# A change to a kernel

A Trainium2 kernel in raw Bass. Each change is traced through the code before it is run; then its result is given, and at the end why.

## The inputs

From the reference program:

~~~python
kernel_name = 'mk_gnn_resnorm_d2_gnn_r16_3ba587'
~~~

The reference program's inputs, by name, type and shape:

~~~text
x: float32 [625, 512]
src: int32 [20625]
dst: int32 [20625]
edge_type_2: int32 [20625]
L0_gnn_W: float32 [512, 512]
L0_gnn_b: float32 [512]
L0_gnn_gamma: float32 [512]
L0_gnn_beta: float32 [512]
L1_gnn_basis1: float32 [30, 512, 512]
L1_gnn_att1: float32 [2, 30]
L1_gnn_gate_w1: float32 [2, 512, 1]
L1_gnn_root1: float32 [512, 512]
L1_gnn_bias1: float32 [512]
L1_gnn_basis2: float32 [30, 512, 512]
L1_gnn_att2: float32 [2, 30]
L1_gnn_gate_w2: float32 [2, 512, 1]
L1_gnn_root2: float32 [512, 512]
L1_gnn_bias2: float32 [512]
~~~

## The kernel

This version passes the check below. Parts that the changes do not touch are left out, as marked.

~~~python
import itertools
from contextlib import ExitStack
import numpy as np
import concourse.bass as bass
from concourse import mybir
F32 = mybir.dt.float32
F32R = mybir.dt.float32r
F16 = mybir.dt.float16
BF16 = mybir.dt.bfloat16
U16 = mybir.dt.uint16
I32 = mybir.dt.int32
ALU = mybir.AluOpType
ACT = mybir.ActivationFunctionType
AX = mybir.AxisListType
P = 128
N = 625
D = 512
E = 20625
NB = 30
R = 2
PC = 125
NC = N // PC
KC = D // P
N2 = N + 1
HALF = ((0, 320), (320, N2 - 320))
T = -(-E // P)
G = 6
NG = T // G
SG = 3
NW = T // SG
W = 16
WIN = R * W
BW = N - 1 + W
ROWS = T // 2
V_GATE, V_BIAS1, V_B, V_GAMMA, V_BETA, NV = 0, 2 * R, 2 * R + 1, 2 * R + 2, 2 * R + 3, 2 * R + 4
assert T == NG * G and T == 2 * ROWS and G == 2 * SG
KB = 16
MB = D // KB
CH = 8
SUB = 4
JB = MB // CH
BG = P // KB
RING = 4
OH = 3 * G
KEYS = NC * WIN
PLACES = PC + PC % 2
WBLK = 6
EPS = 1e-5
WIDE = PC // 16 * 16
SWAPPED = [i ^ 1 for i in range(32)]
FAR = 1024.0
ROUNDING = 1.5 * 2.0 ** 23
def gnn_block(nc, x, src, dst, etype, W0, b0, gamma, beta,
              basis1, att1, gate1, root1, bias1, basis2, att2, gate2, root2, bias2, out):
    ctx = ExitStack()
    def sem(name):
        return ctx.enter_context(nc.semaphore(name))
    def sb(name, shape, dt, scope=ctx):
        return scope.enter_context(nc.sbuf_tensor(name, shape, dt))
    def share(*phases):
        def length(tensors):
            return sum(int(np.prod(shape[1:])) * (2 if dt in (F16, BF16, U16) else 4) for _, shape, dt in tensors)
# ... lines 63 to 74 left out
    with ctx:
# ... lines 76 to 97 left out
        B, edgeT, key, key2, base_b, beyond, vec_rows_q, hlT = (
            reg_x[n] for n in ("B", "edgeT", "key", "key2", "base_b", "beyond", "vec_rows_q", "hlT"))
# ... lines 100 to 105 left out
        xT, z, AT, dinv_b, diag, x_sum, zg = (
            reg_z[n] for n in ("xT", "z", "AT", "dinv_b", "diag", "x_sum", "zg"))
# ... lines 108 to 110 left out
        w0T, hf, root1_lo, root1_hi, root2_raw, root2_lo, root2_hi = (
            reg_q[n] for n in ("w0T", "hf", "root1_lo", "root1_hi", "root2_raw", "root2_lo", "root2_hi"))
        xs = sb("xs", [PC, NC, D], F32)
# ... lines 114 to 131 left out
        S = sb("S", [P, 2, 2, SUB, KB, R], F32)
# ... lines 133 to 140 left out
        bn = sb("bn", [P, 4, KC], F32)
        lst = sb("lst", [PC, NC, 6], F32)
        lag = sb("lag", [PC, NC, 2], F32)
        lrs = sb("lrs", [PC, NC], F32)
        lnm = sb("lnm", [PC, 2, NC], F32)
        gate = sb("gate", [PC, 2, NC, R], F32)
        psM = ctx.enter_context(nc.psum_tensor("psM", [P, 4, 512], F32))
        psE = ctx.enter_context(nc.psum_tensor("psE", [P, 2, 512], F32))
        psW = ctx.enter_context(nc.psum_tensor("psW", [P, 2, 512], F32))
# ... lines 150 to 170 left out
        vchain = sem("vchain")
# ... lines 172 to 178 left out
        xw_ready = sem("xw_ready")
        at_ready, dinv_ready, dinv_b_ready = sem("at_ready"), sem("dinv_ready"), sem("dinv_b_ready")
        at_sum, at_from_sum = sem("at_sum"), sem("at_from_sum")
        z_hi, z_ready = sem("z_hi"), sem("z_ready")
        deg_ready, diag_ready = sem("deg_ready"), sem("diag_ready")
        var_ready, rstd_ready = sem("var_ready"), sem("rstd_ready")
        bn_ready, gelu_done = sem("bn_ready"), sem("gelu_done")
        bb_ready = sem("bb_ready")
        x1_ready = sem("x1_ready")
        t_hi, t_ready = sem("t_hi"), sem("t_ready")
        root_hi, root_ready = sem("root_hi"), sem("root_ready")
        x1_turned = sem("x1_turned")
        gw_ready = sem("gw_ready")
        gate1_in, gate_q_ready, gate_dots = sem("gate1_in"), sem("gate_q_ready"), sem("gate_dots")
        gate_rows_ready, gate_ready = sem("gate_rows_ready"), sem("gate_ready")
        zg_hi, zg_ready = sem("zg_hi"), sem("zg_ready")
        h_sum = sem("h_sum")
        o_ready, out_done = sem("o_ready"), sem("out_done")
        x_pe = {}
        uses, releaser = {}, []
        AHEAD_OF_ATT = 2
        def use(name, by):
            uses[name] = len(releaser)
            releaser.append(by)
        use("dst", "act")
# ... lines 204 to 217 left out
        NBB = -(-NC * R * NC // 4)
        BB_STEPS = [[]] + [[b for b in (2 * i, 2 * i + 1) if b < NBB] for i in range(2 * KC - 1)]
# ... lines 220 to 230 left out
        ROWS_AT = {(0, 0): 0, (1, 0): 1}
        GATE_AT = {(0, 0): 0, (1, 0): 1}
        GATED = (range(0, HALF[0][1] // PC), range(HALF[0][1] // PC, NC))
# ... lines 234 to 247 left out
        def bank(name):
            return psM[:, uses[name] % 4, :]
        def wait_full(eng, name):
            eng.wait_ge(main_full, uses[name] + 1)
        def release(ins, name, by):
            assert releaser[uses[name]] == by
            ins.then_inc(free_act if by == "act" else free_dve, 1)
        def wait_free(pe, name):
            before = uses[name] - 4
            if before >= 0:
                by = releaser[before]
                pe.wait_ge(free_act if by == "act" else free_dve, releaser[:before + 1].count(by))
        def natural(ap):
            return ap.rearrange("p (k m) -> p m k", k=2 * KB)
        def in_q(ap):
            return ap.rearrange("p (m k) -> p m k", k=2 * KB)
        def q_as_natural(ap):
            return ap.rearrange("p (m k) -> p k m", k=2 * KB)
        def as_natural(ap):
            return ap.rearrange("p (k m) -> p k m", k=2 * KB)
        def bases(q):
            first = min(BG * q, NB - BG)
            return slice(first, first + BG)
        def own(q):
            return BG * q - bases(q).start
        SUMMED = (1, 2, 3)
        AT_ORDER = (1, 0, 2, 3, 4)
        def at_sums(c):
            at = SUMMED.index(c) * BW
            return oh_key[0:PC].rearrange("p t k -> p (t k)").bitcast(U16)[:, at:at + N2]
        def wait_at(eng, c):
            if c in SUMMED:
                eng.wait_ge(at_from_sum, SUMMED.index(c) + 1)
            else:
                eng.wait_ge(at_ready, [a for a in range(NC) if a not in SUMMED].index(c) + 1)
        FIRST_IN = 23
        def turned_from(i):
            what, c = turned[i]
            n = slice(c * PC, (c + 1) * PC)
            if what == "xT":
                return xT[:, :, n], bank(turned[i])[:, 0:KC * PC].rearrange("p (k n) -> p k n", k=KC)
            return w0T[:, c, :], bank(turned[i])
        def w_block(L, kc):
            b = L * KC + kc
            return w03[:, b % WBLK] if b % WBLK < 4 else w45[:, b % WBLK - 4]
        def w_full(pp, r):
            b = pp % WBLK
            return (w03_full[:, b] if b < 4 else w45_full[:, b - 4])[:, r, 1, :]
        def w_free(eng, pp):
            if pp == WBLK - 2:
                eng.wait_ge(adj_used, T)
            elif pp == WBLK - 1:
                eng.wait_ge(root_ready, KC)
            elif pp >= WBLK:
                eng.wait_ge(main_full, uses[("Z", 0, NC - 1, R - 1)] + 1)
        TURN_AT = {0: (AHEAD_OF_ATT,), 1: (AHEAD_OF_ATT + 1, NC - 1), 2: (NC, NC + 1), 3: (NC + 2, NC + 3)}
        XW_AT = (0, 0, 0, 0, 0, 1, 1, 2, 2, 3, 5, 5, 6, 8, 9, 9, 11, 11, 12, 13, 13, 14, 14, 15, 17, 18, 18)
        PARTS_AT = (0, 0, 0, 0, 2, 2, 4, 4, 6, 6, 6, 8, 8, 10, 12, 12, 12, 14, 14, 14, 16, 16, 18, 18, 18, 18, 20)
        MERGE_AT = 13
        MORE_AT = 20
        def edge_rows(eng, a, v, arrived):
            whole = E // (2 * P)
            eng.dma_start(rows_i[0:whole, a], v[0:whole * 2 * P].rearrange("(t h e) -> t h e", h=2, e=P)) \
                .then_inc(arrived, 16)
            eng.dma_start(rows_i[whole:ROWS, a].rearrange("t h e -> t (h e)")[:, 0:E - whole * 2 * P],
                          v[whole * 2 * P:E].rearrange("(t e) -> t e", t=1)).then_inc(arrived, 16)
        block = ctx.enter_context(nc.Block())
        @block.sync
        def _(sp):
            sp.wait_ge(rows_set, 3)
            edge_rows(sp, 1, dst, dst_in)
            for p in (slice(0, WIDE), slice(WIDE, PC)):
                sp.dma_start(xs[p], x.rearrange("(c p) o -> p c o", p=PC)[p]).then_inc(x_in, 16)
            for j in range(JB):
                sp.dma_start(w0_raw[32 * j:32 * j + 32], W0.rearrange("(k c j) o -> j k c o", k=2 * KB, c=KC)[j]) \
                    .then_inc(w0_in, 16)
            def load(n):
                L, c, q = n // (CH * SUB), n // SUB % CH, n % SUB
                if n >= RING:
                    sp.wait_ge(basis_used, n - RING + 1)
                rows = (basis1, basis2)[L][bases(q)].rearrange("b (k h c j) o -> c h (b k) (j o)", k=KB, h=2, c=KC)
                sp.dma_start(ring[:, n % RING].rearrange("p j o -> p (j o)"), rows[c // 2, c % 2]) \
                    .then_inc(basis_in[n % RING], 16)
# ... lines 331 to 336 left out
            for c in range(NC):
                sp.wait_ge(o_ready, c + 1)
                for p in (slice(0, WIDE), slice(WIDE, PC)):
                    sp.dma_start(out.rearrange("(c p) o -> p c o", p=PC)[p, c], xs[p, c]).then_inc(out_done, 16)
            sp.wait_ge(out_done, 16 * 2 * NC)
        @block.gpsimd
        def _(pool):
            chained = [0]
            def link(ins):
                chained[0] += 1
                ins.then_inc(pchain, 1)
                pool.wait_ge(pchain, chained[0])
            at = E % P
            for a, value in enumerate((-1, N - 1, 0)):
                nc.gpsimd.memset(rows_i[64:ROWS, a, 1, at:], value).then_inc(rows_set, 1)
            pool.wait_ge(rows_set, 3)
            link(nc.gpsimd.memset(ident[:], 0.0))
# ... lines 354 to 377 left out
            for i, r in itertools.product(range(2), range(R)):
                nc.gpsimd.tensor_tensor(S[:, i, :, :, :, r], mask_k[:].unsqueeze(1).unsqueeze(1).broadcast_to(shape),
                                        att_s[:].rearrange("p q l r -> p l q r")[:, :, :, (i + r) % R].unsqueeze(3)
                                        .broadcast_to(shape), ALU.mult).then_inc(s_ready, 1)
            pool.wait_ge(vec_in, 16 * 6)
            nc.gpsimd.tensor_copy(in_q(vec_rows_q[:]), natural(vec_rows[:])).then_inc(vec_permuted, 1)
            def inverse_root(t, width, by=rstd_ready):
                nc.gpsimd.tensor_tensor(t, t, mhalf[0:t.shape[0], 0:width], ALU.pow).then_inc(by, 1)
            pool.wait_ge(deg_ready, 1)
# ... lines 387 to 390 left out
            nc.gpsimd.tensor_tensor(diag[:], ident[0:PC, 0:PC].unsqueeze(1).broadcast_to(shape),
                                    dinv_p[:].unsqueeze(2).broadcast_to(shape), ALU.mult).then_inc(diag_ready, 1)
            for c in range(NC):
                wait_at(pool, c)
# ... lines 395 to 398 left out
                    pool.dma_start(root1_raw[32 * j:32 * j + 32, kc],
                                   root1.rearrange("(k c j) o -> c j k o", k=2 * KB, c=KC)[kc, j]) \
                        .then_inc(root1_in, 16)
            for f in range(KC):
                pool.wait_ge(var_ready, f + 1)
                inverse_root(bn[:, 2, f:f + 1], 1)
            def root1_low(k):
                pool.wait_ge(root_hi, k + 1)
                nc.gpsimd.tensor_tensor(in_q(root1_lo[:, k]), natural(root1_raw[:, k]), in_q(root1_hi[:, k].bitcast(F32)),
                                        ALU.subtract).then_inc(root_ready, 1)
            for c in range(NC):
                pool.wait_ge(var_ready, KC + 1 + c)
                link(nc.gpsimd.tensor_tensor(lrs[:, c:c + 1], lrs[:, c:c + 1], mhalf[0:PC, 0:1], ALU.pow))
                nc.gpsimd.tensor_tensor(lnm[:, 1, c:c + 1], lnm[:, 0, c:c + 1], lrs[:, c:c + 1], ALU.mult) \
                    .then_inc(rstd_ready, 1)
                if c == 3:
                    root1_low(0)
                    root1_low(1)
            for k in range(2, KC):
                root1_low(k)
            pool.wait_ge(t_ready, NC + 2 * KC)
            for kc in range(KC):
                for j in range(JB):
                    pool.dma_start(root2_raw[32 * j:32 * j + 32, kc],
                                   root2.rearrange("(k c j) o -> c j k o", k=2 * KB, c=KC)[kc, j]) \
# ... lines 424 to 426 left out
            for c in range(NC):
                pool.wait_ge(var_ready, KC + NC + 1 + c)
                inverse_root(lrs[:, c:c + 1], 1)
        @block.tensor
        def _(pe):
            last = [None]
            def mm3(o, l_hi, l_lo, r_hi, r_lo, start, stop):
                nc.tensor.matmul(o, l_hi, r_hi, start=start, stop=False)
                nc.tensor.matmul(o, l_hi, r_lo, start=False, stop=False)
                last[0] = nc.tensor.matmul(o, l_lo, r_hi, start=False, stop=stop)
            def done():
                last[0].then_inc(main_full, 1)
            def basis_part(n):
                cc, q = n // SUB, n % SUB
# ... lines 441 to 454 left out
            def basis_upto(n):
                for i in range(parts_done[0], n + 1):
                    basis_part(i)
                parts_done[0] = max(parts_done[0], n + 1)
            pe.wait_ge(consts, 4)
            def edges_turned(name, a):
                wait_free(pe, name)
                for h in range(2):
                    last[0] = nc.tensor.transpose(bank(name)[:, h:T:2], rows_f[:, a, h, :],
                                                  ident[0:ROWS, 0:ROWS])
                done()
# ... lines 466 to 476 left out
            def turn(i):
                what, c = turned[i]
                pe.wait_ge(x_in if what == "xT" else w0_in, 32 if what == "xT" else 16 * JB)
                wait_free(pe, (what, c))
                for k in range(KC):
                    if what == "xT":
                        last[0] = nc.tensor.transpose(bank(("xT", c))[:, k * PC:(k + 1) * PC],
                                                      xs[:, c, k * P:(k + 1) * P], ident[0:PC, 0:PC])
                    else:
                        last[0] = nc.tensor.transpose(bank(("w0T", c))[:, k * P:(k + 1) * P],
                                                      w0_raw[:, k, c * P:(c + 1) * P], ident[:])
                done()
            def xw_part(i):
                c, k = i // KC, i % KC
                n = slice(c * PC, (c + 1) * PC)
                pe.wait_ge(in_turned, NC + 1 + k if c == 0 else NC + KC)
                if k == 0:
                    wait_free(pe, ("xw", c))
                last[0] = nc.tensor.matmul(bank(("xw", c))[0:PC, :], xT[:, k, n], w0T[:, k], start=(k == 0), stop=(k == KC - 1))
                if k == KC - 1:
                    done()
# ... lines 498 to 512 left out
            def xw_upto(n):
                for i in range(steps_done[0], n):
                    xw_part(i)
                steps_done[0] = max(steps_done[0], n)
# ... lines 517 to 569 left out
            def counts_turned(step):
                for b in BB_STEPS[step]:
                    wait_free(pe, ("bb", b))
                    o = bank(("bb", b)).bitcast(BF16)
                    for i, q in enumerate(range(4 * b, min(4 * b + 4, NC * R * NC))):
                        d, t, s = q // (R * NC), q // NC % R, q % NC
                        last[0] = nc.tensor.transpose(o[0:PC, i * P:i * P + PC],
                                                      B[:, s, t, d * PC:(d + 1) * PC].bitcast(BF16),
                                                      ident16[0:PC, 0:PC])
                    done()
            aggregate0(0, range(2))
            pe.wait_ge(diag_ready, 1)
            for i, (c0, c1) in enumerate(((0, 4), (4, NC))):
                wait_free(pe, ("dinv", i))
                for c in range(c0, c1):
                    last[0] = nc.tensor.matmul(bank(("dinv", i))[:, (c - c0) * PC:(c - c0 + 1) * PC],
                                               ones_f[0:PC, :], diag[:, c, :], start=True, stop=True)
                done()
            basis_upto(FIRST_IN)
            for step in range(2):
                counts_turned(step)
            for f in range(1, KC):
                for h in range(2):
                    aggregate0(f, (h,))
                    counts_turned(2 * f + h)
                basis_upto((None, FIRST_IN + 2, FIRST_IN + 3, FIRST_IN + 5)[f])
            def way_back(f, c):
                pe.wait_ge(gelu_done, f + 1)
                if f == 0:
                    wait_free(pe, ("g", c))
                last[0] = nc.tensor.transpose(bank(("g", c))[0:PC, f * P:(f + 1) * P],
                                              hf[:, f, c * PC:(c + 1) * PC], ident[:])
                if f == KC - 1:
                    done()
            for f in range(KC):
                for c in range(NC - 1):
                    way_back(f, c)
            basis_upto(31)
            for f in range(KC):
                way_back(f, NC - 1)
            def x1_turns(c):
                pe.wait_ge(x1_ready, c + 1)
                if c >= 2:
                    pe.wait_ge(t_ready, c - 1)
                for k in range(KC):
                    last[0] = nc.tensor.transpose(psE[:, c % 2, k * PC:(k + 1) * PC], xs[:, c, k * P:(k + 1) * P],
                                                  ident[0:PC, 0:PC])
                last[0].then_inc(x1_turned, 1)
            def gate_rows_of(h):
                a, n = HALF[h]
                pe.wait_ge(gw_ready, 1)
                pe.wait_ge(t_ready, NC + (h + 1) * KC)
                wait_free(pe, ("gate_rows", h))
                for k in range(KC):
                    for i in range(2):
                        last[0] = nc.tensor.matmul(bank(("gate_rows", h))[0:2 * R, 0:n],
                                                   gw_hl[:, 1, k].rearrange("p i r -> p (i r)"),
                                                   h_hl[:, i, k, a:a + n], start=(k + i == 0),
                                                   stop=(k == KC - 1 and i == 1))
                done()
            def gates_turned(h):
                pe.wait_ge(gate_rows_ready, h + 1)
                wait_free(pe, ("gate", h))
                for i, d in enumerate(GATED[h]):
                    last[0] = nc.tensor.matmul(bank(("gate", h))[0:PC, R * i:R * i + R],
                                               gate_rows[:, d * PC:(d + 1) * PC], pair_sum[:], start=True, stop=True)
                done()
            def z_product(L, c, r, ks):
                hl = (hlT, h_hl)[L]
                n = slice(c * PC, (c + 1) * PC)
                if ks.start == 0:
                    wait_free(pe, ("Z", L, c, r))
                for k in ks:
                    pe.wait_ge(w_lo, R * (KC * L + k) + r + 1)
                    w = w_block(L, k)
                    mm3(bank(("Z", L, c, r))[0:PC, :], hl[:, 0, k, n], hl[:, 1, k, n], w[:, r, 0], w[:, r, 1],
                        k == 0, k == KC - 1)
                if ks.stop == KC:
                    done()
            x1_turns(0)
            basis_upto(32)
            pe.wait_ge(t_ready, 1)
            for r in range(R):
                z_product(0, 0, r, range(0, KC - 1))
            x1_turns(1)
            for r in range(R):
                z_product(0, 0, r, range(KC - 1, KC))
            basis_upto(35)
            for c in range(1, NC):
                pe.wait_ge(t_ready, c + 1)
                for r in range(R):
                    z_product(0, c, r, range(KC))
                    if r == 0 and c + 1 < NC:
                        x1_turns(c + 1)
                    basis_upto(35 + 2 * (R * (c - 1) + r + 1))
            pe.wait_ge(root_ready, KC)
            for h, (a, n) in enumerate(HALF):
                for f in range(KC):
                    wait_free(pe, ("h", f, h))
                    for k in range(KC):
                        mm3(bank(("h", f, h))[:, 0:n], root1_hi[:, k, f * P:(f + 1) * P], root1_lo[:, k, f * P:(f + 1) * P],
                            hlT[:, 0, k, a:a + n], hlT[:, 1, k, a:a + n], k == 0, False)
                    for d in range(NC):
                        if f == 0 and h == 0:
# ... lines 674 to 707 left out
        def _(act):
# ... lines 709 to 715 left out
            def link(ins):
                chained[0] += 1
                ins.then_inc(achain, 1)
                act.wait_ge(achain, chained[0])
            def w_first(pp):
                act.wait_ge(basis_used, SUB * (2 * pp + 1))
                if pp:
                    act.wait_ge(w_merged, pp)
                for r in range(R):
                    nc.scalar.activation(half[:, r, :], psW[:, 0, :], ACT.Copy, scale=mask_h[:, r:r + 1]) \
                        .then_inc(w_half, 1)
            def w_high(pp):
                w_free(act, pp)
                for r in range(R):
                    act.wait_ge(w_both, R * pp + r + 1)
                    nc.scalar.activation(w_block(pp // KC, pp % KC)[:, r, 0, :], w_full(pp, r), ACT.Copy).then_inc(w_hi, 1)
            for a, arrived in ((0, src_in), (2, etype_in)):
                act.wait_ge(arrived, 16 * 2)
                nc.scalar.activation(rows_f[:, a], rows_i[:, a], ACT.Copy).then_inc(side_rows, 1)
            wait_full(act, "dst")
            link(nc.scalar.activation(edgeT[:, 1, :], bank("dst")[:, 0:T], ACT.Copy))
# ... lines 737 to 740 left out
            for c in range(NC):
                nc.scalar.activation(B[:, c, 0, c * PC:(c + 1) * PC], ident[0:PC, 0:PC], ACT.Copy).then_inc(b_zero, 1)
            def turned_out(i):
                wait_full(act, turned[i])
                to, ps = turned_from(i)
                nc.scalar.activation(to, ps, ACT.Copy).then_inc(free_act, 1)
                act.wait_ge(free_act, releaser[:uses[turned[i]] + 1].count("act"))
                act.sem_inc(in_turned, 1)
            def xw_out(c):
                wait_full(act, ("xw", c))
                release(nc.scalar.activation(xw[:, c, :], bank(("xw", c))[0:PC, :], ACT.Copy), ("xw", c), "act")
# ... lines 752 to 766 left out
            for c in SUMMED:
                act.wait_ge(at_sum, SUMMED.index(c) + 1)
                nc.scalar.activation(AT[:, c], at_sums(c), ACT.Copy).then_inc(at_from_sum, 1)
            xw_out(4)
            wait_full(act, "vec")
# ... lines 772 to 775 left out
            for c in range(NC):
                act.wait_ge(dinv_ready, 1 if c == 0 else 2)
                nc.scalar.activation(z[:, 0, c, :], xw[:, c, :], ACT.Copy, scale=dinv_p[:, c:c + 1]).then_inc(z_hi, 1)
            for i, (c0, c1) in enumerate(((0, 4), (4, NC))):
                wait_full(act, ("dinv", i))
# ... lines 781 to 785 left out
            for f in range(KC + 1):
                if f == KC - 1:
                    act.wait_ge(gate1_in, 16 * R)
                    for r in range(R):
                        nc.scalar.activation(in_q(gate_q[:, r]), natural(gate_raw[0:PC, r]), ACT.Copy) \
                            .then_inc(gate_q_ready, 1)
                for b in [b for step in BB_STEPS[2 * f:2 * f + 2] for b in step]:
                    n = min(4, NC * R * NC - 4 * b)
                    wait_full(act, ("bb", b))
                    release(nc.scalar.activation(BB[:, 4 * b * PC:(4 * b + n) * PC].rearrange("p (b n) -> p b n", b=n),
                                                 bank(("bb", b)).bitcast(U16)[0:PC, 0:n * P]
                                                 .rearrange("p (b n) -> p b n", b=n)[:, :, 0:PC], ACT.Copy),
                            ("bb", b), "act")
                if f == 1:
                    w_high(1)
                if f == KC:
                    w_high(2)
                if f:
                    act.wait_ge(bn_ready, f)
                    nc.scalar.activation(hf[:, f - 1, :], hf[:, f - 1, :], ACT.Gelu, bias=bn[:, 1, f - 1:f],
                                         scale=bn[:, 0, f - 1:f]).then_inc(gelu_done, 1)
            w_first(3)
            def root1_high(k):
                act.wait_ge(root1_in, 16 * KC * JB)
                wait_full(act, ("g", NC - 1))
                nc.scalar.activation(in_q(root1_hi[:, k]), natural(root1_raw[:, k]), ACT.Copy).then_inc(root_hi, 1)
            def x1_out(c):
                act.wait_ge(rstd_ready, KC + 1 + c)
                nc.scalar.activation(xs[:, c, :], x_sum[:, c, :], ACT.Identity, bias=lnm[:, 1, c:c + 1],
                                     scale=lrs[:, c:c + 1]).then_inc(x1_ready, 1)
            def x1_hi(c):
                act.wait_ge(x1_turned, c + 1)
                nc.scalar.activation(hlT[:, 0, :, c * PC:(c + 1) * PC],
                                     psE[:, c % 2, 0:KC * PC].rearrange("p (k n) -> p k n", k=KC),
                                     ACT.Copy).then_inc(t_hi, 1)
            act.wait_ge(free_act, releaser[:uses[("bb", NBB - 1)] + 1].count("act"))
            nc.scalar.activation(gate[:, 1, 0], mhalf[0:PC, 0:R], ACT.Sigmoid)
            x1_out(0)
            x1_hi(0)
            x1_out(1)
            w_high(3)
            def rows_out(h):
                a, n = HALF[h]
                wait_full(act, ("gate_rows", h))
                link(nc.scalar.activation(gate_rows[:, a:a + n], bank(("gate_rows", h))[0:2 * R, 0:n], ACT.Copy))
                act.sem_inc(free_act, 1)
                act.sem_inc(gate_rows_ready, 1)
            def gates_of(h):
                wait_full(act, ("gate", h))
                d = slice(GATED[h].start, GATED[h].stop)
                link(nc.scalar.activation(gate[:, 1, d].rearrange("p c r -> p (c r)"),
                                          bank(("gate", h))[0:PC, 0:R * len(GATED[h])], ACT.Sigmoid))
                act.sem_inc(free_act, 1)
                act.sem_inc(gate_ready, 1)
            def z_scaled(L, c, r):
                wait_full(act, ("Z", L, c, r))
                nc.scalar.activation(zg[:, 0, c, r, :], bank(("Z", L, c, r))[0:PC, :], ACT.Copy,
                                     scale=gate[:, L, c, r:r + 1]).then_inc(zg_hi, 1)
            x1_hi(1)
            x1_out(2)
# ... lines 846 to 873 left out
            for h, (a, n) in enumerate(HALF):
                n = min(n, N - a)
                for f in range(KC):
                    i = KC * h + f
                    act.wait_ge(h_sum, i + 1)
                    nc.scalar.activation(h_hl[:, 0, f, a:a + n], h_full[:, 1, f, a:a + n], ACT.Relu).then_inc(t_hi, 1)
                    if i == 2:
                        w_high(6)
# ... lines 882 to 884 left out
            for c in range(NC):
# ... lines 886 to 893 left out
                if c == 1:
                    act.wait_ge(root2_in, 16 * KC * JB)
                    nc.scalar.activation(root2_hi[:], root2_raw[:], ACT.Copy).then_inc(root_hi, 1)
        @block.vector
        def _(dve):
            chained = [0]
            def link(ins):
                chained[0] += 1
                ins.then_inc(vchain, 1)
                dve.wait_ge(vchain, chained[0])
            v = nc.vector
            dve.wait_ge(consts, 4)
# ... lines 906 to 919 left out
            for i, op in enumerate((ALU.min, ALU.max)):
                last = v.tensor_reduce(mm[:, i, :], rows_f[:, 1], AX.X, op)
            last.then_inc(minmax_ready, 1)
            wait_full(dve, "minmax")
            for i, op in enumerate((ALU.min, ALU.max)):
# ... lines 925 to 951 left out
            link(v.scalar_tensor_tensor(out=key_pairs[:], in0=key[:].unsqueeze(2).broadcast_to(shape), scalar=FAR,
                                        in1=key2[:].unsqueeze(2).broadcast_to(shape), op0=ALU.mult, op1=ALU.add))
            def w_merge(pp):
                w_merge_first(pp)
                w_merge_rest(pp)
            def w_merge_first(pp):
                dve.wait_ge(w_half, R * (pp + 1))
                dve.wait_ge(basis_used, SUB * (2 * pp + 2))
                w_free(dve, pp)
                to, first, second = w_full(pp, 0), half[:, 0, :], psW[:, 1, :]
                if pp < KC:
                    to, first, second = in_q(to), natural(first), natural(second)
                v.scalar_tensor_tensor(out=to, in0=second, scalar=mask_h[:, 1:2], in1=first,
                                       op0=ALU.mult, op1=ALU.add).then_inc(w_both, 1)
            def w_merge_rest(pp):
                link(v.scalar_tensor_tensor(out=half[:, 1, :], in0=psW[:, 1, :], scalar=mask_h[:, 0:1],
                                            in1=half[:, 1, :], op0=ALU.mult, op1=ALU.add))
                to, swapped = w_full(pp, 1), half[:, 1, :]
                if pp < KC:
                    to, swapped = in_q(to), natural(swapped)
                link(v.stream_shuffle(to, swapped, SWAPPED))
                dve.sem_inc(w_both, 1)
                dve.sem_inc(w_merged, 1)
            def w_low(pp):
                for r in range(R):
                    dve.wait_ge(w_hi, R * pp + r + 1)
                    upper, lower = (w_block(pp // KC, pp % KC)[:, r, i, :] for i in range(2))
                    v.tensor_tensor(lower, w_full(pp, r), upper.bitcast(F32), ALU.subtract).then_inc(w_lo, 1)
            def window_at(w):
                return nc.values_load(base_i[0:1, w:w + 1], engines=[mybir.EngineType.DVE], min_val=0, max_val=N - 1)
            def add_window(w, at):
                g, h = w // 2, w % 2
                if h == 0:
                    dve.wait_ge(adj_used, G * (g + 1))
                if w:
                    dve.wait_ge(win_added, w)
                to = B[:, :, :, bass.ds(at, W)]
                v.tensor_tensor(to, to, psE[0:PC, g % 2, h * KEYS:(h + 1) * KEYS]
                                .rearrange("p (c t w) -> p c t w", c=NC, t=R), ALU.add).then_inc(win_added, 1)
            def one_hots(out, pairs, first, n, width):
                pair = iota_f[:, 0:width].rearrange("p (k i) -> p k i", i=2)
                shape = [P, n, width // 2, 2]
                return v.tensor_tensor(out, pair.unsqueeze(1).broadcast_to(shape),
                                       pairs[:, first:first + n].unsqueeze(2).broadcast_to(shape), ALU.is_equal)
# ... lines 996 to 1025 left out
            with dve.If(more > 0):
                ROUND = 9
# ... lines 1028 to 1030 left out
                with dve.Fori(0, more) as r:
# ... lines 1032 to 1046 left out
                    with dve.Fori(0, T) as t:
                        dve.wait_ge(round_step, (r + 1) * ROUND + 1)
                        v.tensor_scalar(oh_src[:, 0, 0:P], iota_f[:, 0:P], edgeT[:, 0, bass.ds(t, 1)], None, ALU.is_equal)
                        v.tensor_scalar(oh_key[:, 0, :], iota_f[:, 0:KEYS], key[:, bass.ds(t, 1)], None,
                                        ALU.is_equal).then_inc(gen_ready, 1)
                        at = nc.values_load(tile_i[0:1, bass.ds(t, 1)], engines=[mybir.EngineType.DVE], min_val=0,
                                            max_val=N - 1)
                        to = B[:, :, :, bass.ds(at, W)]
                        dve.wait_ge(gen_used, r * T + t + 1)
                        v.tensor_tensor(to, to, psE[0:PC, 0, 0:NC * WIN]
                                        .rearrange("p (c t w) -> p c t w", c=NC, t=R), ALU.add).then_inc(gen_added, 1)
                        dve.wait_ge(gen_added, r * T + t + 1)
            def counts_of(c):
                sums = at_sums(c) if c in SUMMED else AT[:, c]
                v.tensor_tensor(sums, B[:, c, 0, 0:N2], B[:, c, 1, 0:N2], ALU.add) \
                    .then_inc(at_sum if c in SUMMED else at_ready, 1)
            for c in (1, 2, 0, 3, 4):
                counts_of(c)
            w_merge(1)
            wait_full(dve, "deg")
            link(v.tensor_copy(deg[:], bank("deg")[0:PC, 0:2 * NC:2]))
            dve.sem_inc(free_dve, 1)
            dve.sem_inc(deg_ready, 1)
            for c in range(NC):
                dve.wait_ge(dinv_ready, 1 if c == 0 else 2)
                dve.wait_ge(z_hi, c + 1)
                v.scalar_tensor_tensor(out=z[:, 1, c, :], in0=xw[:, c, :], scalar=dinv_p[:, c:c + 1],
                                       in1=z[:, 0, c, :].bitcast(F32), op0=ALU.mult, op1=ALU.subtract) \
                    .then_inc(z_ready, 1)
            dve.wait_ge(dinv_b_ready, 2)
            def bn_finish(f):
                e = slice(f, f + 1)
                dve.wait_ge(rstd_ready, f + 1)
                link(v.tensor_tensor(bn[:, 0, e], bn[:, 2, e], vecT[:, f, V_GAMMA:V_GAMMA + 1], ALU.mult))
                link(v.tensor_tensor(bn[:, 3, e], bn[:, 3, e], bn[:, 0, e], ALU.mult))
                v.tensor_tensor(bn[:, 1, e], bn[:, 3, e], vecT[:, f, V_BETA:V_BETA + 1], ALU.add).then_inc(bn_ready, 1)
            for f in range(KC):
                e = slice(f, f + 1)
                for h, (a, n) in enumerate(HALF):
                    n = min(n, N - a)
                    wait_full(dve, ("agg0", f, h))
                    link(v.tensor_tensor(hf[:, f, a:a + n], bank(("agg0", f, h))[:, 0:n], dinv_b[:, a:a + n], ALU.mult))
                    dve.sem_inc(free_dve, 1)
                    last = v.bn_stats(bst[:, f, h, :], hf[:, f, a:a + n])
                    if h == 0 and f:
                        bn_finish(f - 1)
                link(last)
                link(v.bn_aggr(bag[:, f, :], bst[:, f].rearrange("p h s -> p (h s)")))
                v.tensor_scalar(bn[:, 2, e], bag[:, f, 1:2], EPS, None, ALU.add).then_inc(var_ready, 1)
                if f == 0:
                    dve.wait_ge(vec_ready, 1)
                link(v.tensor_tensor(bn[:, 3, e], bag[:, f, 0:1], vecT[:, f, V_B:V_B + 1], ALU.add))
                link(v.tensor_tensor(bn[:, 3, e], vecT[:, f, V_B:V_B + 1], bn[:, 3, e], ALU.subtract))
                if f < 2:
                    w_low(f)
                if f == 2:
                    w_merge(2)
            bn_finish(KC - 1)
            def statistics(c, full):
                link(v.bn_stats(lst[:, c, :], full))
                link(v.bn_aggr(lag[:, c, :], lst[:, c, :]))
            def variance(c):
                v.tensor_scalar(lrs[:, c:c + 1], lag[:, c, 1:2], EPS, None, ALU.add).then_inc(var_ready, 1)
            def normalise(c, full, ready):
                dve.wait_ge(rstd_ready, KC + NC + 1 + c)
                v.tensor_scalar(xs[:, c, :], full, lag[:, c, 0:1], lrs[:, c:c + 1], ALU.subtract, ALU.mult) \
                    .then_inc(ready, 1)
            def residual_sum(c):
                wait_full(dve, ("g", c))
                link(v.scalar_tensor_tensor(out=in_q(x_sum[:, c, :]), in0=natural(xs[:, c, :]), scalar=2.0,
                                            in1=in_q(bank(("g", c))[0:PC, :]), op0=ALU.mult, op1=ALU.add))
                dve.sem_inc(free_dve, 1)
            def x1_lo(c):
                dve.wait_ge(t_hi, c + 1)
                n = slice(c * PC, (c + 1) * PC)
                v.tensor_tensor(hlT[:, 1, :, n], psE[:, c % 2, 0:KC * PC].rearrange("p (k n) -> p k n", k=KC),
                                hlT[:, 0, :, n].bitcast(F32), ALU.subtract).then_inc(t_ready, 1)
            def spread_of(c, ahead=None):
                v.bn_stats(lst[:, c, :], x_sum[:, c, :]).then_inc(vchain, 1)
                chained[0] += 1
                known = chained[0]
                if ahead is not None:
                    ahead()
                dve.wait_ge(vchain, known)
                link(v.bn_aggr(lag[:, c, :], lst[:, c, :]))
                v.tensor_scalar(lnm[:, 0, c:c + 1], lag[:, c, 0:1], -1.0, None, ALU.mult)
                variance(c)
            def gates_dotted(c):
                dve.wait_ge(x1_ready, c + 1)
                for r in range(R):
                    link(v.scalar_tensor_tensor(out=products[0:PC], in0=xs[:, c, :], scalar=1.0, in1=gate_q[:, r],
                                                op0=ALU.mult, op1=ALU.mult, accum_out=gate[:, 0, c, r:r + 1]))
                    dve.sem_inc(gate_dots, 1)
            def z_part(L, c, r):
                dve.wait_ge(zg_hi, (L * NC + c) * R + r + 1)
                link(v.scalar_tensor_tensor(out=zg[:, 1, c, r, :], in0=bank(("Z", L, c, r))[0:PC, :],
                                            scalar=gate[:, L, c, r:r + 1], in1=zg[:, 0, c, r, :].bitcast(F32),
                                            op0=ALU.mult, op1=ALU.subtract))
                dve.sem_inc(free_dve, 1)
                dve.sem_inc(zg_ready, 1)
            w_low(2)
            residual_sum(0)
            spread_of(0, lambda: residual_sum(1))
            spread_of(1, lambda: residual_sum(2))
            dve.wait_ge(free_act, releaser[:uses[("bb", NBB - 1)] + 1].count("act"))
            v.memset(hlT[:, :, :, N:N2].bitcast(F32), 0.0)
            w_merge_first(3)
            x1_lo(0)
            w_merge_rest(3)
            residual_sum(3)
            w_low(3)
            residual_sum(4)
            x1_lo(1)
            spread_of(2)
            dve.wait_ge(gate_q_ready, R)
            gates_dotted(0)
            gw = vecT[:, :, V_GATE:V_GATE + 2 * R].rearrange("p k (l r) -> p l k r", l=2)
            link(v.tensor_copy(gw_hl[:, :, :, 0], gw))
            v.tensor_tensor(gw_hl[:, :, :, 1], gw, gw_hl[:, :, :, 0].bitcast(F32), ALU.subtract).then_inc(gw_ready, 1)
            for c in range(NC):
                dve.wait_ge(gate_ready, c + 1)
                dve.wait_ge(x1_ready, min(c + 2, NC))
                for r in range(R):
                    z_part(0, c, r)
                if c + 1 < NC:
                    gates_dotted(c + 1)
                if c == 1:
                    w_merge(4)
                elif c == 3:
                    w_merge(5)
# ... lines 1177 to 1188 left out
            for h, (a, n) in enumerate(HALF):
                n = min(n, N - a)
                for f in range(KC):
# ... lines 1192 to 1198 left out
                    dve.sem_inc(h_sum, 1)
                    dve.wait_ge(t_hi, NC + i + 1)
                    v.scalar_tensor_tensor(out=h_hl[:, 1, f, a:a + n], in0=t, scalar=0.0,
                                           in1=h_hl[:, 0, f, a:a + n].bitcast(F32), op0=ALU.max, op1=ALU.subtract) \
                        .then_inc(t_ready, 1)
                    if i == 1:
                        w_merge(6)
# ... lines 1206 to 1233 left out
_INS = ["x", "src", "dst", "edge_type_2", "L0_gnn_W", "L0_gnn_b", "L0_gnn_gamma", "L0_gnn_beta",
        "L1_gnn_basis1", "L1_gnn_att1", "L1_gnn_gate_w1", "L1_gnn_root1", "L1_gnn_bias1",
        "L1_gnn_basis2", "L1_gnn_att2", "L1_gnn_gate_w2", "L1_gnn_root2", "L1_gnn_bias2"]
def kernel(**inputs):
# ... lines 1238 to 1241 left out
    for name in _INS:
        a = np.ascontiguousarray(inputs[name])
        arrays[f"in_{name}_dram"] = a
        args.append(nc.dram_tensor(f"in_{name}_dram", a.shape, mybir.dt.from_np(a.dtype), kind="ExternalInput").ap())
    out = nc.dram_tensor("out_0_dram", (N, D), F32, kind="ExternalOutput").ap()
# ... lines 1247 to 1250 left out
~~~

## The check

Each version is built for the chip and then run in the instruction-level simulator with its race detector on. The run must end, and the outputs must be finite and agree with the reference within bounds. A version can fail by a data race, a semaphore race, a deadlock, NaN or inf, wrong values, a read of memory that it has not written, or a refusal by the build. The simulator fills memory that was never written with NaN and refuses most reads of bytes that still belong to an earlier tile. The race detector takes semaphore waits and drains, with what follows from them, as order. Queue order serves between TensorE's matmuls and transposes, except in the row-tile case below; on another engine it does not order a compute instruction's write after an earlier compute instruction's read, whatever the distance. It also counts as data races, when nothing orders them, two engines on one PSUM bank and 32-partition quadrant, reads included; two matmuls from different row tiles of one tiling mode into one bank and quadrant; and two Pool instructions in which different Q7 cores both read or both write the same 16 partitions, the cores being counted from each operand's start partition. A wait on an engine's compute instruction covers its earlier compute instructions. Most reads of SBUF or PSUM bytes last written under another tensor's name are refused, padding included.

## Change 1, to the kernel above

~~~diff
--- before.py
+++ after.py
@@ -188,6 +188,7 @@
         t_hi, t_ready = sem("t_hi"), sem("t_ready")
         root_hi, root_ready = sem("root_hi"), sem("root_ready")
         x1_turned = sem("x1_turned")
+        first_hi, first_lo = sem("first_hi"), sem("first_lo")
         gw_ready = sem("gw_ready")
         gate1_in, gate_q_ready, gate_dots = sem("gate1_in"), sem("gate_q_ready"), sem("gate_dots")
         gate_rows_ready, gate_ready = sem("gate_rows_ready"), sem("gate_ready")
@@ -281,6 +282,8 @@
             else:
                 eng.wait_ge(at_ready, [a for a in range(NC) if a not in SUMMED].index(c) + 1)
         FIRST_IN = 23
+        GELU_FIRST = 2 * PC
+        HALF_K = KC // 2
         def turned_from(i):
             what, c = turned[i]
             n = slice(c * PC, (c + 1) * PC)
@@ -408,6 +411,9 @@
                                         ALU.subtract).then_inc(root_ready, 1)
             for c in range(NC):
                 pool.wait_ge(var_ready, KC + 1 + c)
+                if c == 0:
+                    inverse_root(lrs[:, 0:1], 1)
+                    continue
                 link(nc.gpsimd.tensor_tensor(lrs[:, c:c + 1], lrs[:, c:c + 1], mhalf[0:PC, 0:1], ALU.pow))
                 nc.gpsimd.tensor_tensor(lnm[:, 1, c:c + 1], lnm[:, 0, c:c + 1], lrs[:, c:c + 1], ALU.mult) \
                     .then_inc(rstd_ready, 1)
@@ -594,7 +600,7 @@
                     counts_turned(2 * f + h)
                 basis_upto((None, FIRST_IN + 2, FIRST_IN + 3, FIRST_IN + 5)[f])
             def way_back(f, c):
-                pe.wait_ge(gelu_done, f + 1)
+                pe.wait_ge(gelu_done, f + 1 + (f == KC - 1 and (c + 1) * PC > GELU_FIRST))
                 if f == 0:
                     wait_free(pe, ("g", c))
                 last[0] = nc.tensor.transpose(bank(("g", c))[0:PC, f * P:(f + 1) * P],
@@ -612,7 +618,8 @@
                 if c >= 2:
                     pe.wait_ge(t_ready, c - 1)
                 for k in range(KC):
-                    last[0] = nc.tensor.transpose(psE[:, c % 2, k * PC:(k + 1) * PC], xs[:, c, k * P:(k + 1) * P],
+                    b, at = (c % 2, k) if c else (k // HALF_K, k % HALF_K)
+                    last[0] = nc.tensor.transpose(psE[:, b, at * PC:(at + 1) * PC], xs[:, c, k * P:(k + 1) * P],
                                                   ident[0:PC, 0:PC])
                 last[0].then_inc(x1_turned, 1)
             def gate_rows_of(h):
@@ -648,9 +655,11 @@
                     done()
             x1_turns(0)
             basis_upto(32)
+            pe.wait_ge(first_lo, 1)
+            z_product(0, 0, 0, range(0, HALF_K))
             pe.wait_ge(t_ready, 1)
-            for r in range(R):
-                z_product(0, 0, r, range(0, KC - 1))
+            z_product(0, 0, 0, range(HALF_K, KC - 1))
+            z_product(0, 0, 1, range(0, KC - 1))
             x1_turns(1)
             for r in range(R):
                 z_product(0, 0, r, range(KC - 1, KC))
@@ -802,8 +811,9 @@
                     w_high(2)
                 if f:
                     act.wait_ge(bn_ready, f)
-                    nc.scalar.activation(hf[:, f - 1, :], hf[:, f - 1, :], ACT.Gelu, bias=bn[:, 1, f - 1:f],
-                                         scale=bn[:, 0, f - 1:f]).then_inc(gelu_done, 1)
+                    for n in ((slice(0, GELU_FIRST), slice(GELU_FIRST, N)) if f == KC else (slice(0, N),)):
+                        nc.scalar.activation(hf[:, f - 1, n], hf[:, f - 1, n], ACT.Gelu, bias=bn[:, 1, f - 1:f],
+                                             scale=bn[:, 0, f - 1:f]).then_inc(gelu_done, 1)
             w_first(3)
             def root1_high(k):
                 act.wait_ge(root1_in, 16 * KC * JB)
@@ -820,8 +830,11 @@
                                      ACT.Copy).then_inc(t_hi, 1)
             act.wait_ge(free_act, releaser[:uses[("bb", NBB - 1)] + 1].count("act"))
             nc.scalar.activation(gate[:, 1, 0], mhalf[0:PC, 0:R], ACT.Sigmoid)
-            x1_out(0)
-            x1_hi(0)
+            act.wait_ge(x1_turned, 1)
+            for k, ready in ((slice(0, HALF_K), first_hi), (slice(HALF_K, KC), t_hi)):
+                nc.scalar.activation(hlT[:, 0, k, 0:PC],
+                                     psE[:, k.start // HALF_K, 0:HALF_K * PC].rearrange("p (k n) -> p k n", k=HALF_K),
+                                     ACT.Copy).then_inc(ready, 1)
             x1_out(1)
             w_high(3)
             def rows_out(h):
@@ -964,16 +977,20 @@
                 v.scalar_tensor_tensor(out=to, in0=second, scalar=mask_h[:, 1:2], in1=first,
                                        op0=ALU.mult, op1=ALU.add).then_inc(w_both, 1)
             def w_merge_rest(pp):
+                w_merge_second(pp)
+                w_merge_swap(pp)
+            def w_merge_second(pp):
                 link(v.scalar_tensor_tensor(out=half[:, 1, :], in0=psW[:, 1, :], scalar=mask_h[:, 0:1],
                                             in1=half[:, 1, :], op0=ALU.mult, op1=ALU.add))
+            def w_merge_swap(pp):
                 to, swapped = w_full(pp, 1), half[:, 1, :]
                 if pp < KC:
                     to, swapped = in_q(to), natural(swapped)
                 link(v.stream_shuffle(to, swapped, SWAPPED))
                 dve.sem_inc(w_both, 1)
                 dve.sem_inc(w_merged, 1)
-            def w_low(pp):
-                for r in range(R):
+            def w_low(pp, types=range(R)):
+                for r in types:
                     dve.wait_ge(w_hi, R * pp + r + 1)
                     upper, lower = (w_block(pp // KC, pp % KC)[:, r, i, :] for i in range(2))
                     v.tensor_tensor(lower, w_full(pp, r), upper.bitcast(F32), ALU.subtract).then_inc(w_lo, 1)
@@ -1062,11 +1079,13 @@
                     .then_inc(at_sum if c in SUMMED else at_ready, 1)
             for c in (1, 2, 0, 3, 4):
                 counts_of(c)
-            w_merge(1)
+            w_merge_first(1)
+            w_merge_second(1)
             wait_full(dve, "deg")
             link(v.tensor_copy(deg[:], bank("deg")[0:PC, 0:2 * NC:2]))
             dve.sem_inc(free_dve, 1)
             dve.sem_inc(deg_ready, 1)
+            w_merge_swap(1)
             for c in range(NC):
                 dve.wait_ge(dinv_ready, 1 if c == 0 else 2)
                 dve.wait_ge(z_hi, c + 1)
@@ -1097,10 +1116,12 @@
                     dve.wait_ge(vec_ready, 1)
                 link(v.tensor_tensor(bn[:, 3, e], bag[:, f, 0:1], vecT[:, f, V_B:V_B + 1], ALU.add))
                 link(v.tensor_tensor(bn[:, 3, e], vecT[:, f, V_B:V_B + 1], bn[:, 3, e], ALU.subtract))
-                if f < 2:
-                    w_low(f)
-                if f == 2:
+                if f == 0:
+                    w_low(0)
+                elif f == 1:
                     w_merge(2)
+                elif f == 2:
+                    w_low(1)
             bn_finish(KC - 1)
             def statistics(c, full):
                 link(v.bn_stats(lst[:, c, :], full))
@@ -1144,17 +1165,38 @@
                                             op0=ALU.mult, op1=ALU.subtract))
                 dve.sem_inc(free_dve, 1)
                 dve.sem_inc(zg_ready, 1)
-            w_low(2)
+            def statistics_begun(c):
+                v.bn_stats(lst[:, c, :], x_sum[:, c, :]).then_inc(vchain, 1)
+                chained[0] += 1
+                return chained[0]
+            def spread_ended(c, known):
+                dve.wait_ge(vchain, known)
+                link(v.bn_aggr(lag[:, c, :], lst[:, c, :]))
+                if c:
+                    v.tensor_scalar(lnm[:, 0, c:c + 1], lag[:, c, 0:1], -1.0, None, ALU.mult)
+                variance(c)
+            w_low(2, (0,))
             residual_sum(0)
-            spread_of(0, lambda: residual_sum(1))
-            spread_of(1, lambda: residual_sum(2))
+            known0 = statistics_begun(0)
+            residual_sum(1)
+            spread_ended(0, known0)
+            known1 = statistics_begun(1)
+            dve.wait_ge(rstd_ready, KC + 1)
+            v.tensor_scalar(xs[:, 0, :], x_sum[:, 0, :], lag[:, 0, 0:1], lrs[:, 0:1], ALU.subtract, ALU.mult) \
+                .then_inc(x1_ready, 1)
+            w_low(2, (1,))
+            spread_ended(1, known1)
             dve.wait_ge(free_act, releaser[:uses[("bb", NBB - 1)] + 1].count("act"))
             v.memset(hlT[:, :, :, N:N2].bitcast(F32), 0.0)
-            w_merge_first(3)
-            x1_lo(0)
-            w_merge_rest(3)
+            for k, upper, lower in ((slice(0, HALF_K), (first_hi, 1), first_lo), (slice(HALF_K, KC), (t_hi, 1), t_ready)):
+                dve.wait_ge(*upper)
+                v.tensor_tensor(hlT[:, 1, k, 0:PC],
+                                psE[:, k.start // HALF_K, 0:HALF_K * PC].rearrange("p (k n) -> p k n", k=HALF_K),
+                                hlT[:, 0, k, 0:PC].bitcast(F32), ALU.subtract).then_inc(lower, 1)
+            w_merge(3)
+            residual_sum(2)
+            w_low(3)
             residual_sum(3)
-            w_low(3)
             residual_sum(4)
             x1_lo(1)
             spread_of(2)
~~~

### Trace

1. Hunks in order.
- New semaphores `first_hi`, `first_lo`; constants `GELU_FIRST` = 250, `HALF_K` = 2.
- Pool: for c = 0, only `inverse_root(lrs[:, 0:1], 1)`, no `lnm`.
- PE: `way_back` waits a different `gelu_done` value; `x1_turns(0)` spreads over psE banks 0 and 1; z_product(0,0,0) starts after `first_lo`.
- ACT: the last Gelu is in two parts; `x1_out(0)` and `x1_hi(0)` go, replaced by two half copies into `hlT`.
- DVE: `w_merge_rest` is split, and `w_merge_swap(1)` moves behind the deg copy. `w_merge(2)` moves to f = 1 and `w_low(1)` to f = 2. `w_low` takes types. Row chunk 0 is normalised on DVE. `residual_sum(2)` moves behind `w_merge(3)`.

2. Gelu counts. f = 0..2 give 1, 2, 3; f = 3 gives 4 (columns 0:250) and 5 (250:625). `way_back(3, c)` waits 4 for c = 0, 1, since 125 and 250 are not above 250, and 5 for c = 2, 3, 4. Chunk 1 ends at column 250, inside part one. For f < 3 the added term is False, so 0. The parts are disjoint and in place. Any `gelu_done` wait in an omitted line cannot be checked.

3. rstd chain. `spread_ended(0, known0)` waits for bn_stats, links bn_aggr, and `variance(0)` raises `var_ready` to KC+1 = 5. Pool waits 5, and `inverse_root` raises `rstd_ready` to 5, one increment as before, so the later numbers 6..9 hold. DVE waits `rstd_ready` >= KC + 1 before reading `lrs[:, 0:1]`. `lag[:, 0]` was linked. Both pointer scalars are fp32 and start at partition 0, which the Trainium skill's page on DVE scalar operands requires only to share a dtype. `lnm[:, :, 0]` is no longer written; its printed reader `x1_out(0)` is removed. The following Pool instruction touches column 1, with all operands starting at partition 0, so the same cores own the same partitions.

4. Write of `xs[:, 0, :]` by DVE. The earlier DVE read in `residual_sum(0)` is inside `link`, so it has completed. `x_sum[:, 0]` was written by that linked instruction. The PE transpose of `xs` waits `x1_ready` >= 1.

5. Can `x1_ready` >= 1 be met by ACT's increment for chunk 1? ACT reaches `x1_out(1)` after `act.wait_ge(x1_turned, 1)`, and PE raises `x1_turned` only after its own `x1_ready` wait. The increments are DVE then ACT, ordered through PE. `gates_dotted(0)` also follows DVE's own increment. This closes.

6. psE. For c = 0, k = 0, 1 fill bank 0 columns 0:250 and k = 2, 3 fill bank 1 columns 0:250. ACT waits `x1_turned` 1, reads bank 0 (`first_hi`), then bank 1 (`t_hi` = 1). DVE reads bank 0 after `first_hi`, when ACT is at most in bank 1, and bank 1 after `t_hi` 1. No bank is shared at one time. `x1_turns(1)` overwrites bank 1; PE has already passed `pe.wait_ge(t_ready, 1)`, which comes from DVE's bank 1 read, itself after ACT's. `x1_turns(2)` into bank 0 waits `t_ready` >= 1, which covers DVE's earlier `first_lo` read. Bank 1's older readers in `add_window` precede DVE's `x1_ready` increment.

7. `hlT` aliases B's region. ACT keeps the `free_act` wait for the last "bb" ahead of its copies, and DVE keeps it ahead of the memset of column 625. PE's first product reads k = 0, 1 of both halves: `first_lo` follows `first_hi`, so both are written. k = 2 waits `t_ready` 1.

8. `w_lo` order: w_low(0), (1), (2, r0), (2, r1), (3) gives 1..8 in the order z_product expects. z(0,0,0) with k = 2 waits 5; z(0,0,1) with k = 2 waits 6; k = 3 waits 7 and 8.

9. `w_merge(2)` at f = 1: it needs `w_half` 6 and `basis_used` 24. The ACT loop over f is printed and holds no `w_first(2)`, so that call lies ahead of it. Part 23 comes from `basis_upto(FIRST_IN)` ahead of aggregate0(1). No wait there needs DVE's f = 2. `w_low(1)` at f = 2 waits `w_hi` 4, from `w_high(1)` in ACT's f = 1 pass, whose bank inputs depend on nothing later in DVE. `w_high(2)` in pass f = 4 needs `w_both` 6, already given.

10. Does `w_merge_swap(1)` behind `wait_full(dve, "deg")` close a cycle? `half[:, 1]` is linked by `w_merge_second(1)`, and ACT's `w_first(2)` waits `w_merged` 2, so the bytes stay safe. A cycle would need PE to wait on `w_merged` 2 ahead of deg, or ACT to run `w_first(2)` or `w_high(1)` ahead of `at_from_sum`. PE's order around deg, `basis_part` and some ACT lines are left out. The printed `basis_upto(FIRST_IN)` comes after deg's consumers (`diag_ready`), where parts up to 23 are naturally taken. No cycle is shown.

11. Moving `residual_sum(2)`: z(0,0,1) may need its bank freed by g2. DVE gets there after `w_merge(3)`, which needs `w_half` 8 (ACT's `w_first(3)`, ahead of the half copies) and `basis_used` 32 (PE's `basis_upto(31)`, ahead of `x1_turns(0)`). z(0,0,0) may need g1, freed by `residual_sum(1)` earlier. Releases keep the order 0..4, so the counts stand. `way_back(f, 4)` needs at most g0. `w_low(3)` waits `w_high(3)`, which follows `x1_out(1)`, and that needs only `rstd_ready` 6 after `spread_ended(1)`. `x1_lo(1)` needs `x1_turns(1)`, which PE reaches after `residual_sum(2)`. No cycle.

12. vchain: known0 = m, residual_sum(1) takes m+1, and the wait for m then passes. known1 is waited before bn_aggr(1), with no link between. Numbers agree.

13. Weighing: no fault was found in the printed lines. The riskiest new access is `x1_turns(1)` into psE bank 1, which now holds half of chunk 0; `pe.wait_ge(t_ready, 1)` closes it. The residual risk is a deadlock in the omitted order around deg and `w_merged`. The forecast is a pass.

Verdict before the run: it passes the check (chance of passing: 82 in 100).

### Result

The version passed the check. It also gave the right result on a Trainium2 chip.

## Why change 1 passed

A near version failed with a data race:

~~~text
PsumBankConflict: PSUM bank conflict (core 0): DVE READ(psE) and the earlier Activation READ(psE) both use PSUM bank 4, partitions 0-31, and nothing orders them: the earlier instruction is Activation instruction #77 and engine DVE is only synchronized with Activation instructions through #76.
Prior Instruction I-2359 : ACT Activation out=[dt.float32r@hlT_set+1252:[[5008, 128], [626, 2], [1, 125]]] in=[dt.float32@psE_set+250:[[1024, 128], [1, 250]], 0, 1, 0] func=ActivationFunctionType.Copy  update:S[t_hi]++1
[cut]
~~~

From that version to this one:

~~~diff
--- before.py
+++ after.py
@@ -619,5 +619,6 @@
                     pe.wait_ge(t_ready, c - 1)
                 for k in range(KC):
-                    last[0] = nc.tensor.transpose(psE[:, c % 2, k * PC:(k + 1) * PC], xs[:, c, k * P:(k + 1) * P],
+                    b, at = (c % 2, k) if c else (k // HALF_K, k % HALF_K)
+                    last[0] = nc.tensor.transpose(psE[:, b, at * PC:(at + 1) * PC], xs[:, c, k * P:(k + 1) * P],
                                                   ident[0:PC, 0:PC])
                 last[0].then_inc(x1_turned, 1)
@@ -833,5 +834,5 @@
             for k, ready in ((slice(0, HALF_K), first_hi), (slice(HALF_K, KC), t_hi)):
                 nc.scalar.activation(hlT[:, 0, k, 0:PC],
-                                     psE[:, 0, k.start * PC:k.stop * PC].rearrange("p (k n) -> p k n", k=HALF_K),
+                                     psE[:, k.start // HALF_K, 0:HALF_K * PC].rearrange("p (k n) -> p k n", k=HALF_K),
                                      ACT.Copy).then_inc(ready, 1)
             x1_out(1)
@@ -1116,8 +1117,10 @@
                 link(v.tensor_tensor(bn[:, 3, e], bag[:, f, 0:1], vecT[:, f, V_B:V_B + 1], ALU.add))
                 link(v.tensor_tensor(bn[:, 3, e], vecT[:, f, V_B:V_B + 1], bn[:, 3, e], ALU.subtract))
-                if f < 2:
-                    w_low(f)
-                if f == 2:
+                if f == 0:
+                    w_low(0)
+                elif f == 1:
                     w_merge(2)
+                elif f == 2:
+                    w_low(1)
             bn_finish(KC - 1)
             def statistics(c, full):
@@ -1189,5 +1192,5 @@
                 dve.wait_ge(*upper)
                 v.tensor_tensor(hlT[:, 1, k, 0:PC],
-                                psE[:, 0, k.start * PC:k.stop * PC].rearrange("p (k n) -> p k n", k=HALF_K),
+                                psE[:, k.start // HALF_K, 0:HALF_K * PC].rearrange("p (k n) -> p k n", k=HALF_K),
                                 hlT[:, 0, k, 0:PC].bitcast(F32), ALU.subtract).then_inc(lower, 1)
             w_merge(3)
~~~

The easiest place to break was chunk 0's split through psE. ACT's second half-copy may overlap DVE's first subtraction, because DVE waits only for `first_hi`.

The near version read both halves from `psE[:, 0, k.start * PC:k.stop * PC]`, that is columns 0:250 and 250:500 of one bank. Its message names ACT's `t_hi` copy at `psE_set+250` and a DVE read in bank 4, with DVE synchronized only through ACT instruction #76. The DVE instruction is likely the subtraction that increments `first_lo`, and #76 likely the `first_hi` copy.

Here `b, at = (c % 2, k) if c else (k // HALF_K, k % HALF_K)` puts k = 0, 1 in psE bank 0 and k = 2, 3 in psE bank 1. Both readers use `psE[:, k.start // HALF_K, 0:HALF_K * PC]`. While ACT reads bank 1, DVE reads bank 0; DVE reads bank 1 only after `t_hi` reaches 1. PE overwrites bank 1 in `x1_turns(1)` only after `pe.wait_ge(t_ready, 1)`.

The deciding rule is that two engines may not use one PSUM bank and quadrant unordered, reads included. The check and the message state it. The Trainium skill's PSUM page agrees and reports read-against-read collisions as real hardware errors. The near version on a chip: not run.

The trace in hindsight. Step 6 decided it: "DVE reads bank 0 after `first_hi`, when ACT is at most in bank 1". That is the separation the near version lacked. Step 13 ranked PE's overwrite of bank 1 as riskiest instead; that access is closed as stated.



Step 10 rested on left-out lines around deg and on a guess that parts up to 23 are "naturally taken". Step 9 inferred the place of `w_first(2)` from its absence in the printed loop. The passing runs show that neither order deadlocks; the exact hidden order stays unseen. The trace named no second fault.

To carry over. When a PSUM tile's evacuation is split so that one engine starts on the first part while another still reads the second, check that the parts lie in different banks, since disjoint columns of one bank and quadrant still conflict, even read against read.
